# A change to a kernel

A Trainium2 kernel in raw Bass. Each change is traced through the code before it is run; then its result is given, and at the end why.

## The inputs

From the reference program:

~~~python
kernel_name = 'mk_seq_postln_d2_jaxref_r8_6ba805'
~~~

The reference program's inputs, by name, type and shape:

~~~text
L0_attn_inputs: float32 [16, 256, 128]
L0_attn_ln1_g: float32 [128]
L0_attn_ln1_b: float32 [128]
L0_attn_ln2_g: float32 [128]
L0_attn_ln2_b: float32 [128]
L0_attn_tm_mix_k: float32 [128]
L0_attn_tm_mix_v: float32 [128]
L0_attn_tm_mix_r: float32 [128]
L0_attn_tm_Wk: float32 [128, 128]
L0_attn_tm_Wv: float32 [128, 128]
L0_attn_tm_Wr: float32 [128, 128]
L0_attn_time_decay: float32 [128]
L0_attn_time_first: float32 [128]
L0_attn_Wo: float32 [128, 128]
L0_attn_cm_mix_k: float32 [128]
L0_attn_cm_mix_r: float32 [128]
L0_attn_cm_Wk: float32 [128, 512]
L0_attn_cm_Wv: float32 [512, 128]
L0_attn_cm_Wr: float32 [128, 128]
L0_ffn_router_w: float32 [128, 8]
L0_ffn_router_b: float32 [8]
L0_ffn_w1: float32 [8, 128, 1024]
L0_ffn_b1: float32 [8, 1024]
L0_ffn_w2: float32 [8, 512, 128]
L0_ffn_b2: float32 [8, 128]
L1_attn_W_qkv: float32 [128, 384]
L1_attn_qn_w: float32 [128]
L1_attn_kn_w: float32 [128]
L1_attn_W_out: float32 [128, 128]
L1_attn_b_out: float32 [128]
L1_ffn_gamma_x: float32 [128]
L1_ffn_gamma_slot: float32 [128]
L1_ffn_slot_embeds: float32 [8, 64, 128]
L1_ffn_w1: float32 [128, 512]
L1_ffn_w2: float32 [512, 128]
~~~

## The kernel

This version passes the check below. Parts that the changes do not touch are left out, as marked.

~~~python
from contextlib import ExitStack
import concourse.bass as bass
from concourse import mybir
ALU = mybir.AluOpType
ACT = mybir.ActivationFunctionType
F32 = mybir.dt.float32
BF16 = mybir.dt.bfloat16
I32 = mybir.dt.int32
AX = mybir.AxisListType.X
P = 128
U = 2
C_IDENT, C_UPPER, C_BLOCK, C_HEADS = 0, 128, 256, 384
C_FIRST, C_TILE, C_COUNT, C_RESET, C_DIAG, C_END = 400, 408, 448, 480, 736, 752
(V_G1, V_B1, V_G2, V_B2, V_MK, V_MV, V_MR, V_CK, V_CR, V_DECAY, V_FIRST, V_QN, V_N) = range(13)
R_KN, R_BOUT, R_GX, R_GS, R_N = range(5)
class Chain:
    def __init__(self, eng, sem, turn=0, per_turn=0):
        self.eng, self.sem, self.turn, self.per_turn, self.n = eng, sem, turn, per_turn, 0
    def step(self, ins):
        ins.then_inc(self.sem, 1)
        self.n += 1
        return self.n
    def wait(self, n=None):
        n = self.n if n is None else n
        self.eng.wait_ge(self.sem, self.turn * self.per_turn + n if self.per_turn else n)
    def close(self):
        assert self.n == self.per_turn, f"per_turn should be {self.n}"
# ... lines 28 to 30 left out
def two_layer_kernel(nc, x_in, vecs_in, rows_in, consts_in, w, out):
    SEQ, T, D = x_in.shape
    NT = T // P
# ... lines 34 to 39 left out
    XC = XH // P
# ... lines 41 to 43 left out
    SLOTS = w["slots"].shape[0]
    SC = SLOTS // P
    N129 = D + 1
# ... lines 47 to 54 left out
    with ctx:
# ... lines 56 to 68 left out
        def sb(name, shape, dt=F32, scope=ctx):
            return scope.enter_context(nc.sbuf_tensor(name, shape, dt))
        banks = ctx.enter_context(nc.psum_tensor("banks", [P, 8, 512], F32))
        def bank(u, k, lo=0, hi=512):
            return banks[:, 4 * u + k, lo:hi]
        consts = sb("consts", [P, C_END])
# ... lines 75 to 77 left out
        ident = consts[:, C_IDENT:C_IDENT + P]
        ones_bf = sb("ones_bf", [P, P], BF16)
# ... lines 80 to 85 left out
        GC = GLU // P
# ... lines 87 to 94 left out
        ident_bf = sb("ident_bf", [P, P], BF16)
        gx_col = sb("gx_col", [P, 1])
# ... lines 97 to 140 left out
        def bufs(name, shape, dt=F32, scope=rw):
            return [sb(f"{name}{u}", shape, dt, scope) for u in range(U)]
# ... lines 143 to 216 left out
        slots_ready = sem("slots_of_turn_ready", rwkv_sems)
# ... lines 218 to 250 left out
        def bufs(name, shape, dt=F32, scope=ex):
            return [sb(f"{name}{u}", shape, dt, scope) for u in range(U)]
# ... lines 253 to 293 left out
            def step(parts, s, h):
                for u in range(U):
                    if "S" in parts and u < pairs_of(parts, "S"):
                        sp.wait_ge(y_rows_ready[u], s + 2)
                        sp.dma_start(sorted_y[bass.ds((s * U + u) * P, P), :], y_rows[u][:, :]
                                     ).then_inc(y_stored[u], 16)
                    if "W" in parts and not (isinstance(s, int) and (s + 3) * U + u >= USED_TILES):
                        settle(sp, lin_ready[u], s + 2, sp_passed)
                        load_w1(s + 3, (h + 1) % 2, u)
# ... lines 303 to 319 left out
        def experts_tensor(pe):
            def expert_of(turn, u):
                return pe.value_load(tile_expert[0:1, bass.ds(turn * U + u, 1)], min_val=0, max_val=E - 1)
            def step(parts, i, h):
                s = i * 2 + h
                for u in range(U):
                    if "S" in parts and u < pairs_of(parts, "S"):
                        e2 = expert_of(s, u)
                        pe.wait_ge(hidden_ready[u], s + 1)
                        pe.wait_ge(y_rows_ready[u], s + 1)
                        dst = bank(u, 3, 0, D)
                        for c in range(XC):
                            last = pe.matmul(dst, hidden[u][:, c, :], w2[:, bass.ds(e2, 1), c, :].squeeze(1),
                                             start=(c == 0), stop=(c == XC - 1))
                        last.then_inc(down_ready[u], 1)
                    if "F" in parts and u < pairs_of(parts, "F"):
                        parity = (h + 1) % 2
                        pe.wait_ge(w1_loaded[parity][u], (i + (h + 1) // 2) * 16 + 16)
                        pe.wait_ge(xg_cols_ready[u], s + 2)
                        for k, first, done in ((2, XC, gate_in_ready), (1, 0, lin_ready)):
                            for c in range(XC):
                                lo = (first + c) * P
                                last = pe.matmul(bank(u, k, c * P, (c + 1) * P),
                                                 w1[parity][u][:, lo:lo + P], xg_cols[u][:, :],
                                                 start=True, stop=True)
                            last.then_inc(done[u], 1)
                    if u == 0 and "T" in parts:
                        for v in range(U):
                            pe.wait_ge(xg_loaded[h][v], i * 16 + 32)
                            if "F" in parts:
                                pe.wait_ge(xg_cols_ready[v], s + 2)
                            pe.transpose(bank(v, 0, 0, P), xg[h][v][:, :], ident).then_inc(xg_turned[v], 1)
# ... lines 352 to 358 left out
        def experts_scalar(act):
            def step(parts, i, h):
                s = i * 2 + h
                for u in range(U):
                    if "F" in parts and u < pairs_of(parts, "F"):
                        e1 = act.value_load(tile_expert[0:1, bass.ds((s + 1) * U + u, 1)], min_val=0, max_val=E - 1)
                        act.wait_ge(gate_in_ready[u], s + 2)
                        for c in range(XC):
                            act.activation(gate[u][:, c, :], bank(u, 2, c * P, (c + 1) * P), ACT.Sigmoid,
                                           bias=b1_cols[:, bass.ds(e1 * GC + XC + c, 1)]
                                           ).then_inc(gate_ready[u], 1)
                    if "T" in parts:
                        act.wait_ge(xg_turned[u], s + 3)
                        if "F" in parts:
                            act.wait_ge(lin_ready[u], s + 2)
                        act.activation(xg_cols[u][:, :], bank(u, 0, 0, P), ACT.Copy).then_inc(xg_cols_ready[u], 1)
# ... lines 375 to 381 left out
            def step(parts, i, h):
                s = i * 2 + h
                for u in range(U):
                    if "S" in parts and u < pairs_of(parts, "S"):
                        e2 = dve.value_load(tile_expert[0:1, bass.ds(s * U + u, 1)], min_val=0, max_val=E - 1)
                        dve.wait_ge(down_ready[u], s + 1)
                        dve.wait_ge(y_stored[u], s * 16 + 16)
                        dve.tensor_tensor(y_rows[u][:, :], bank(u, 3, 0, D),
                                          b2_rows[:, bass.ds(e2, 1), :].squeeze(1), ALU.add
                                          ).then_inc(y_rows_ready[u], 1)
                    if "F" in parts and u < pairs_of(parts, "F"):
                        e1 = dve.value_load(tile_expert[0:1, bass.ds((s + 1) * U + u, 1)], min_val=0, max_val=E - 1)
                        dve.wait_ge(lin_ready[u], s + 2)
                        for c in range(XC):
                            dve.wait_ge(gate_ready[u], (s + 1) * XC + c + 1)
                            last = dve.scalar_tensor_tensor(hidden[u][:, c, :], bank(u, 1, c * P, (c + 1) * P),
                                                            b1_cols[:, bass.ds(e1 * GC + c, 1)], gate[u][:, c, :],
                                                            ALU.add, ALU.mult)
                        last.then_inc(hidden_ready[u], 1)
# ... lines 401 to 420 left out
            def step(s, h):
                for u in range(U):
                    row = row_of(s + 4, u)
                    settle(pool, xg_turned[u], s + 3, pool_passed)
                    fetch(row, h, u)
# ... lines 426 to 442 left out
        with nc.Block() as block:
# ... lines 444 to 499 left out
            def _(pe):
                def turn(dst, src, done):
                    for j in range(NT):
                        last = pe.transpose(dst[:, j * P:(j + 1) * P], src[:, j, :], ident)
                    last.then_inc(done, 1)
# ... lines 505 to 508 left out
                def step(parts, n, m, c, r):
# ... lines 510 to 567 left out
                    def receptance(u):
                        pe.wait_ge(R["relu_ready"][u], c * 2 + 1)
                        now, before = mixed["cm_Wr"]
                        for j in range(NT):
                            dst = bank(u, 3, j * D, (j + 1) * D)
# ... lines 573 to 577 left out
                    def ranks():
                        pe.wait_ge(chosen_ready, r + 1)
                        pe.wait_ge(R["rc_done"][1], c + 1 if "C" in parts else r + 1)
                        def dst(first):
# ... lines 582 to 648 left out
            def _(act):
                act.wait_ge(vecs_in_sem, 16)
                act.activation(exp_decay[:, :], vec(V_DECAY), ACT.Exp).then_inc(decay_exp, 1)
                def normalise(k, t, u, src, dst):
                    rstd, shift = norms[k][1:]
# ... lines 654 to 657 left out
                    for j in range(NT):
                        act.activation(dst[u][:, j, :], src[u][:, j, :], ACT.Identity,
                                       bias=shift[u][:, j:j + 1], scale=rstd[u][:, j:j + 1]
                                       ).then_inc(R[f"normed{k}_ready"][u], 1)
                def step(parts, n, m, c, r):
                    def below(u, which, sign, offset):
                        act.activation(below_peak[u][:, which, :], delta[u][:, :], ACT.Relu,
                                       bias=offset, scale=sign).then_inc(R["args_ready"][u], 1)
# ... lines 666 to 682 left out
                    def second_columns(u):
                        act.wait_ge(R["turned2"][u], c + 1)
                        act.activation(h2_cols[u][:, 1:T + 1], bank(u, 0, 0, T), ACT.Identity,
                                       bias=vec(V_B2), scale=vec(V_G2)).then_inc(R["h2_ready"][u], 1)
                    def first_columns(u):
                        act.wait_ge(R["turned1"][u], n + 1)
                        act.activation(h1_cols[u][:, 1:T + 1], bank(u, 1, 0, T), ACT.Identity,
                                       bias=vec(V_B1), scale=vec(V_G1)).then_inc(R["h1_ready"][u], 1)
# ... lines 691 to 711 left out
                    if parts == "CR":
                        act.wait_ge(layer1_w_sem, 16 * 5)
                        act.wait_ge(rows_in_sem, 48)
                        for k in range(SC):
                            act.activation(square_junk[:, :], slot_rows[:, k, :], ACT.Square,
                                           accum_out=slot_sq[:, k, 0:1]).then_inc(slot_sq_ready, 1)
# ... lines 718 to 770 left out
            def _(pool):
# ... lines 772 to 787 left out
                def to_rstd(p, k, e, t, u):
                    mean_var, rstd, shift = norms[k]
# ... lines 790 to 798 left out
                def step(parts, n, m, c, r):
# ... lines 800 to 802 left out
                    def find_places(r):
# ... lines 804 to 810 left out
                        half = E // 2
# ... lines 812 to 877 left out
            def _(dve):
# ... lines 879 to 888 left out
                prep.wait()
                prep.step(dve.tensor_tensor(U_PLUS_W, NEG_W, vec(V_FIRST), ALU.add))
                prep.wait()
# ... lines 892 to 902 left out
                def spread(q, k, u, taken):
                    settle(dve, q.sem, q.turn * q.per_turn + taken, vec_passed)
# ... lines 905 to 910 left out
                def exponents(q, u, highest_run):
                    q.wait(highest_run)
# ... lines 913 to 927 left out
                def kept_part(q, m, u, state_run):
                    dve.wait_ge(R["exps_ready"][u], m * 3 + 3)
                    q.wait(state_run)
# ... lines 931 to 933 left out
                def both_parts(q, u, kept):
                    q.wait(kept)
                    return q.step(dve.tensor_tensor(frac[u][:, :, :], frac[u][:, :, :], take[u][:, 0, :, :], ALU.add))
                def multiplied(q, u, both):
                    q.wait(both)
                    return q.step(dve.tensor_tensor(product[u][:, :], frac[u][:, 1, 0:T // 2],
                                                    frac[u][:, 1, T // 2:T], ALU.mult))
                def inverse(q, u, product_run):
                    q.wait(product_run)
# ... lines 943 to 948 left out
                def mixed_values(q, u, received):
                    q.wait(received)
# ... lines 951 to 960 left out
                def best_logit(q):
                    q.wait(2)
                    q.step(dve.tensor_reduce(best[:, :], logits[:, :, :], AX, ALU.max))
                def candidates(q):
                    q.wait(3)
                    q.step(dve.tensor_tensor(candidate[:, :, :], logits[:, :, :],
                                             best[:, :].unsqueeze(2).to_broadcast(wide), ALU.is_ge))
                def preferences(q):
                    q.wait(4)
                    q.step(dve.tensor_tensor(candidate[:, :, :], candidate[:, :, :],
                                             preference.unsqueeze(1).to_broadcast(wide), ALU.mult))
                def first_candidate(q, r):
                    q.wait(5)
                    q.step(dve.tensor_reduce(first_of[:, bass.ds(r * TURN_TILES, TURN_TILES)], candidate[:, :, :], AX, ALU.max))
                def choice(q, r):
                    q.wait(6)
# ... lines 977 to 989 left out
                def own_places(q):
                    dve.wait_ge(places_ready, TURNS)
                    dve.wait_ge(pool_place, (TURNS - 1) * PLACE_STEPS)
                    q.wait(q.step(dve.tensor_tensor(own_place[:, :, :], place[:, 0:TURN_TILES, :],
                                                    chosen[:, 0:TURN_TILES, :], ALU.mult)))
                    q.wait(q.step(dve.tensor_reduce(last_place[:, :], own_place[:, :, :], AX, ALU.add)))
                    dve.tensor_copy(last_slots[:, :], last_place[:, :]).then_inc(slots_ready, 1)
# ... lines 997 to 1013 left out
                def second_sum(q, c, u, gate):
                    dve.wait_ge(R["x01_ready"][u], c + 2)
                    q.wait(gate)
                    return q.step(dve.scalar_tensor_tensor(gated[u][:, :, :], gated[u][:, :, :], 0.5,
                                                           x01[u][:, :, :], ALU.mult, ALU.add))
                def second_stats(q, u, added):
                    q.wait(added)
                    return stats(q, 3, gated, u)
                def step(parts, n, m, c, r):
# ... lines 1023 to 1043 left out
                    if parts == "N":
# ... lines 1045 to 1049 left out
                        prep.wait()
# ... lines 1051 to 1135 left out
                def then(ins):
                    c.wait(c.step(ins))
# ... lines 1138 to 1163 left out
        rwkv_sems.close()
        l1 = ExitStack()
        def bufs(name, shape, dt=F32, scope=l1):
            return [sb(f"{name}{u}", shape, dt, scope) for u in range(U)]
# ... lines 1168 to 1192 left out
        v_rows = bufs("v_rows", [P, NT, N129])
        kv_heads = bufs("kv_heads", [P, D + HEADS])
        norm_inv = bufs("norm_inv", [P, NT, HEADS])
# ... lines 1196 to 1213 stand in the diff
        out_inv = bufs("out_inv", [P, NT])
        final = bufs("final", [P, NT, D])
        ones_set = sem("ones_set", l1)
        mix_read = sem("mix_read", l1)
        wout_read = sem("wout_read", l1)
        vec_a, vec_f, vec_b = pair("vec_a", l1), pair("vec_f", l1), pair("vec_b", l1)
        pool_a, pool_b, pool_e = pair("pool_a", l1), pair("pool_b", l1), pair("pool_e", l1)
# ... lines 1221 to 1233 stand in the diff
        last_looped = STEPS_LOOPED + 1
        STAGES = (("G", 3), ("E", 2), ("A", 1), ("F", 0), ("B", -1), ("C", -2))
        def pipeline(eng, step):
            def place(turn, k):
                return k % 2, turn + k // 2
# ... lines 1239 to 1245 left out
        def live(s):
# ... lines 1247 to 1256 stand in the diff
            def _(sp):
                def step(at, parts):
                    if "C" in parts:
                        u, n = at(-2)
                        sp.wait_ge(S["final_ready"][u], n * NT + NT)
                        sp.dma_start(out_rows[bass.ds(n * 2 + u, 1)].squeeze(0), final[u][:, :, :]
                                     ).then_inc(S["final_stored"][u], 16)
# ... lines 1264 to 1267 left out
            def _(pe):
                def turn(dst, src, u, done):
                    for j in range(NT):
                        last = pe.transpose(dst[:, j * P:(j + 1) * P], src[u][:, j, 0:D], ident)
                    last.then_inc(S[done][u], 1)
                def step(at, parts):
                    a, f, b = "A" in parts, "F" in parts, "B" in parts
                    ua, na = at(1)
                    uf, nf = at(0)
                    ub, nb = at(-1)
                    def keep_busy(times):
                        if not b:
                            for _ in range(times):
                                pe.matmul(banks[:, 7, :], ident, slot_cols[:, :], start=True, stop=True)
                    def hidden_chunks(chunks):
                        for c in chunks:
                            if c >= 2:
                                pe.wait_ge(S["gelu_ready"][ub], nb * HC + c - 1)
                            pe.matmul(banks[:, 6 + c % 2, :], ffn_w1[:, c * P:(c + 1) * P], slots_cols[ub][:, :],
                                      start=True, stop=True).then_inc(S["hid_ready"][ub], 1)
                    def process(slots):
                        for s in slots:
                            for c in range(HC):
                                last = pe.matmul(banks[:, 6, s * D:(s + 1) * D], act_cols[ub][:, c, s * P:(s + 1) * P],
                                                 ffn_w2[:, c, :], start=(c == 0), stop=(c == HC - 1))
                        return last
# ... lines 1294 to 1302 stand in the diff
                        for j in range(NT):
# ... lines 1304 to 1314 stand in the diff
                            pe.wait_ge(S["combine_ready"][ub], nb + 1)
# ... lines 1316 to 1336 stand in the diff
                        turn(banks[:, 0, :], q_rows, ua, "q_turned")
                        for j in range(NT):
                            last = pe.matmul(banks[:, 1, 0:N129], k_rows[ua][:, j, :], v_rows[ua][:, j, :],
# ... lines 1340 to 1343 left out
                    if a:
                        keep_busy(0 if f else 1)
                        pe.wait_ge(S["q_cols_ready"][ua], na * 2 + ua + 1)
                        pe.wait_ge(S["kv_heads_ready"][ua], na * 2 + 2)
                        for j in range(NT):
                            last = pe.matmul(banks[:, 1, j * (D + HEADS):(j + 1) * (D + HEADS)],
                                             q_cols[ua][:, j * P:(j + 1) * P], kv_heads[ua][:, :],
# ... lines 1351 to 1365 stand in the diff
                    if a:
                        keep_busy(0 if f else 1)
                        pe.wait_ge(S["att_rows_ready"][ua], na * 2 + ua + 1)
                        turn(banks[:, 0, :], att, ua, "att_turned")
                    if b:
                        process((1,))
                    if a:
                        keep_busy(1)
                        pe.wait_ge(S["att_cols_ready"][ua], na * 2 + ua + 1)
                        for j in range(NT):
                            last = pe.matmul(banks[:, 1, j * D:(j + 1) * D],
# ... lines 1377 to 1391 stand in the diff
                        pe.wait_ge(S["xb_ready"][ue], ne * NT + NT)
                        turn(banks[:, 0, :], xb, ue, "xb_turned")
                    if f:
                        if a:
                            pe.wait_ge(wout_read, na * 2 + ua + 2)
                        else:
# ... lines 1398 to 1416 stand in the diff
                            for s in range(SC):
                                last = pe.matmul(banks[:, 7, j * N129:(j + 1) * N129],
# ... lines 1419 to 1424 stand in the diff
            def _(act):
                act.wait_ge(layer1_w_sem, 16 * 5)
                def step(at, parts):
                    a, f, b = "A" in parts, "F" in parts, "B" in parts
                    ua, na = at(1)
                    uf, nf = at(0)
                    ub, nb = at(-1)
                    def gelus(chunks):
                        for c in chunks:
# ... lines 1434 to 1442 stand in the diff
                        act.activation(qk_squares[ua][:, :, :], banks[:, 0:2, 0:2 * D], ACT.Square
                                       ).then_inc(S["qk_squared"][ua], 1)
# ... lines 1445 to 1453 stand in the diff
                        act.activation(q_cols[ua][:, :], banks[:, 0, 0:T], ACT.Relu, scale=vec(V_QN)
# ... lines 1455 to 1467 stand in the diff
                        act.wait_ge(S["xb_turned"][ue], ne + 1)
                        act.activation(cols[ue][:, :], banks[:, 0, 0:T], ACT.Copy).then_inc(S["xb_cols_ready"][ue], 1)
                    if f:
# ... lines 1471 to 1483 stand in the diff
                    for j in range(NT):
# ... lines 1485 to 1487 left out
                def step(at, parts):
                    a = "A" in parts
                    ua, na = at(1)
                    def to_rstd(u, var_sem, value, mv, dst, done, c):
                        pool.wait_ge(var_sem, value)
                        c.step(pool.tensor_tensor(dst[u][:, :], mv[u][:, :, 1], eps[:, EPS_LN, 0:NT], ALU.add))
                        c.wait()
                        pool.tensor_tensor(dst[u][:, :], dst[u][:, :], neg_half[:, 0:NT], ALU.pow).then_inc(done, 1)
# ... lines 1496 to 1503 left out
                    if a:
# ... lines 1505 to 1508 left out
                        c.wait()
# ... lines 1510 to 1515 left out
                    if "F" in parts:
                        u, n = at(0)
                        pool.wait_ge(S["xc_ready"][u], n * NT + NT)
# ... lines 1519 to 1523 left out
                    if a:
# ... lines 1525 to 1532 left out
                        c.wait()
                        pool.tensor_tensor(rstd[ua][:, :], var_eps[ua][:, :], neg_half[:, 0:2 * NT], ALU.pow
                                           ).then_inc(S["rstd_a"][ua], 1)
                        c.close()
                for u in range(U):
                    pool.wait_ge(y_stored[u], 16 + 16 * ((USED_TILES + U - 1 - u) // U))
# ... lines 1539 to 1545 stand in the diff
                    dve.sem_inc(S["final_stored"][u], 16)
                    dve.sem_inc(S["mix_added"][u], 1)
                def stats_of(c, src, moments, mean_var, done):
                    for j in range(NT):
                        c.step(dve.bn_stats(moments[:, j, :], src[:, j, :]))
                    settle(dve, c.sem, c.turn * c.per_turn + c.n, vec_passed)
# ... lines 1552 to 1559 left out
                def step(at, parts):
                    a, f, b = "A" in parts, "F" in parts, "B" in parts
                    ua, na = at(1)
# ... lines 1563 to 1573 stand in the diff
                        dve.wait_ge(S["qk_squared"][ua], na + 1)
                        dve.tensor_reduce(qk_sq[ua][:, :].rearrange("p (m j) -> p j m", j=NT),
# ... lines 1576 to 1587 stand in the diff
                        dve.wait_ge(S["v_rows_ready"][ua], na + 1)
                        for j in range(NT):
                            dve.tensor_scalar(q_rows[ua][:, j, :], banks[:, j, 0:D], qk_rms[ua][:, j:j + 1],
                                              None, ALU.mult).then_inc(S["q_rows_ready"][ua], 1)
                        for j in range(NT):
                            ca.step(dve.scalar_tensor_tensor(k_rows[ua][:, j, :], banks[:, j, D:2 * D],
                                                             qk_rms[ua][:, NT + j:NT + j + 1], rows[:, R_KN, :],
                                                             ALU.mult, ALU.mult))
                        ca.wait()
# ... lines 1597 to 1607 stand in the diff
                                          ALU.mult).then_inc(S["kv_heads_ready"][ua], 1)
                        dve.tensor_scalar(kv_heads[ua][:, D:D + HEADS], consts[:, C_HEADS:C_HEADS + HEADS],
                                          banks[:, 1, D:D + 1], None, ALU.mult).then_inc(S["kv_heads_ready"][ua], 1)
                    if "C" in parts:
                        uc, nc_ = at(-2)
                        dve.wait_ge(S["final_stored"][uc], nc_ * 16 + 16)
                        dve.wait_ge(S["rstd_b"][uc], nc_ + 1)
                        normalised(final[uc], summed_b[uc], mean_var_b[uc], rstd_b[uc], S["final_ready"][uc])
                    if a:
                        o = banks[:, 1, 0:NT * (D + HEADS)].rearrange("p (j n) -> p j n", j=NT)
                        dve.wait_ge(S["att_ready"][ua], na * 2 + ua + 1)
                        ca.step(dve.tensor_scalar(norm_inv[ua][:, :, :], o[:, :, D:D + HEADS], 1e-6, None, ALU.add))
                        ca.wait()
                        ca.step(dve.reciprocal(norm_inv[ua][:, :, :], norm_inv[ua][:, :, :]))
                        ca.wait()
                        dve.tensor_tensor(att[ua][:, :, :].rearrange("p j (h d) -> p j h d", d=DH),
# ... lines 1624 to 1629 stand in the diff
                                                  y_got[ue][:, :, :], ALU.add))
                        ce.wait()
# ... lines 1632 to 1640 stand in the diff
                    if a:
                        dve.wait_ge(S["wout_ready"][ua], na * 2 + ua + 1)
                        dve.wait_ge(S["xb_bias_ready"][ua], na + 1)
                        ca.step(dve.tensor_tensor(summed[ua][:, :, :], xb_bias[ua][:, :, :],
                                                  banks[:, 1, 0:T].rearrange("p (j d) -> p j d", d=D), ALU.add))
                        ca.wait()
# ... lines 1647 to 1649 left out
                    if b:
                        dve.wait_ge(S["proc_ready"][ub], nb + 1)
                        dve.tensor_copy(processed[ub][:, :, 0:D], banks[:, 6, :].rearrange("p (s d) -> p s d", d=D)
                                        ).then_inc(S["processed_ready"][ub], 1)
                    if f:
                        dve.wait_ge(S["token_peak_turned"][uf], nf * 2 + uf + 1)
                        dve.tensor_tensor(token_shift[uf][:, :, :],
                                          consts[0:NT, C_DIAG:C_DIAG + NT].unsqueeze(2).to_broadcast([NT, NT, P]),
                                          token_turned[0:NT, :].unsqueeze(1).to_broadcast([NT, NT, P]),
                                          ALU.mult).then_inc(S["token_shift_ready"][uf], 1)
                    if a:
# ... lines 1661 to 1676 stand in the diff
                        dve.wait_ge(S["kept"][ub], nb + 1)
                        cb.step(dve.reciprocal(out_inv[ub][:, :], o[:, :, D]))
                        cb.wait()
                        for j in range(NT):
                            last = dve.scalar_tensor_tensor(summed_b[ub][:, j, :], o[:, j, 0:D], out_inv[ub][:, j:j + 1],
                                                            x_kept[ub][:, j, :], ALU.mult, ALU.add)
                            cb.step(last)
                        cb.wait()
                        dve.sem_inc(mix_read, 1)
                        dve.sem_inc(S["mix_added"][ub], 1)
# ... lines 1687 to 1712 left out
def kernel(**inputs):
# ... lines 1714 to 1726 left out
    consts = give("consts_dram", _constants(_np))
# ... lines 1728 to 1735 left out
~~~

## The check

Each version is built for the chip and then run in the instruction-level simulator with its race detector on. The run must end, and the outputs must be finite and agree with the reference within bounds. A version can fail by a data race, a semaphore race, a deadlock, NaN or inf, wrong values, a read of memory that it has not written, or a refusal by the build. The simulator fills memory that was never written with NaN and refuses most reads of bytes that still belong to an earlier tile.

## Change 1, to the kernel above

~~~diff
--- before.py
+++ after.py
@@ -1196,18 +1196,17 @@
         att = bufs("att", [P, NT, D])
         att_cols = bufs("att_cols", [P, T])
         xc = bufs("xc", [P, NT, D])
-        xn = bufs("xn", [P, NT, N129])
+        xn = bufs("xn", [P, NT, D])
         xn_cols = bufs("xn_cols", [P, T])
-        slot_peak = bufs("slot_peak", [P, SC], BF16)
+        slot_peak = bufs("slot_peak", [P, SC])
+        chunk_peak = bufs("chunk_peak", [P, T], BF16)
         token_peak = bufs("token_peak", [P, NT], BF16)
-        slot_shift = bufs("slot_shift", [SC, SC, P], BF16)
         token_shift = bufs("token_shift", [NT, NT, P], BF16)
-        slot_logits = bufs("slot_logits", [P, SC, T])
-        slot_top = bufs("slot_top", [P, SC])
+        slot_exps = bufs("slot_exps", [P, SC, T])
+        slot_sums = bufs("slot_sums", [P, SC])
         dispatch = bufs("dispatch", [P, NT, SLOTS])
         combine = bufs("combine", [P, SC, T])
         slot_inv = bufs("slot_inv", [P, SC])
-        slots_n = bufs("slots_n", [P, SC, D])
         slots_cols = bufs("slots_cols", [P, SLOTS])
         act_cols = bufs("act_cols", [P, HC, SLOTS])
         processed = bufs("processed", [P, SC, N129])
@@ -1221,13 +1220,13 @@
         vec_e = pair("vec_e", l1)
         names = """idx_ready y_gathered var_a rstd_a var_b rstd_b var_e rstd_e qk_squared kept mix_added xb_ready
             xb_bias_ready xb_turned xb_cols_ready qk_ready qk_sq_ready qk_rms_ready q_rows_ready
-            k_rows_ready v_rows_ready kv_heads_ready xc_ready xn_ready xn_cols_ready by_slot_ready slot_logits_ready
-            token_peak_ready by_token_shifted dispatch_ready token_shift_ready by_slot_shifted combine_ready
-            slots_ready slots_n_ready slots_turned slots_cols_ready hid_ready gelu_ready proc_ready
+            k_rows_ready v_rows_ready kv_heads_ready xc_ready xn_ready xn_cols_ready by_slot_ready slot_exps_ready
+            shares_ready token_peak_ready dispatch_ready token_shift_ready by_slot_shifted combine_ready
+            slots_ready slots_cols_ready hid_ready gelu_ready proc_ready
             processed_ready mix_ready final_ready final_stored""".split()
         S = {n: pair(n, l1) for n in names}
         counted_over_both = """q_turned q_cols_ready kv_sum_ready att_ready att_rows_ready att_turned att_cols_ready wout_ready
-            xn_turned slot_peak_ready slot_peak_turned slot_shift_ready by_token_ready token_peak_turned""".split()
+            xn_turned slot_peak_ready chunk_peak_ready chunk_peak_turned shares_turned token_peak_turned""".split()
         for n in counted_over_both:
             S[n] = [sem(n, l1)] * U
         STEPS_LOOPED = 2 * ((SEQ - 5) // 2)
@@ -1247,10 +1246,10 @@
             return "".join(part for part, k in STAGES if 0 <= s + k < SEQ)
         def tile_of(u, n):
             return bass.ds((n * 2 + u) * NT, NT)
-        LT, L = banks[:, 2:4, :], banks[:, 4:6, :]
+        LT = banks[:, 2:4, :]
         def by_slot(s):
             return banks[:, 2 + s // 2, (s % 2) * T:(s % 2 + 1) * T]
-        peak_turned = banks[:, 5, 0:P // 2].bitcast(BF16)
+        peak_turned = banks[:, 5, 0:T // 2].bitcast(BF16)
         token_turned = banks[:, 1, 0:P // 2].bitcast(BF16)
         with nc.Block() as block:
             @block.sync
@@ -1294,9 +1293,7 @@
                     if f:
                         keep_busy(2)
                         pe.wait_ge(S["xn_ready"][uf], nf * NT + NT)
-                        if b:
-                            pe.wait_ge(S["slots_n_ready"][ub], nb + 1)
-                        turn(banks[:, 4, :], xn, uf, "xn_turned")
+                        turn(banks[:, 5, :], xn, uf, "xn_turned")
                     if a:
                         pe.wait_ge(S["xb_cols_ready"][ua], na + 1)
                         pe.wait_ge(wout_read, na * 2 + ua + 1)
@@ -1304,11 +1301,6 @@
                             last = pe.matmul(banks[:, j, 0:3 * D], cols[ua][:, j * P:(j + 1) * P], w_qkv[:, :],
                                              start=True, stop=True)
                         last.then_inc(S["qk_ready"][ua], 1)
-                    if b:
-                        pe.wait_ge(S["slots_n_ready"][ub], nb + 1)
-                        for s in range(SC):
-                            last = pe.transpose(banks[:, 6, s * P:(s + 1) * P], slots_n[ub][:, s, :], ident)
-                        last.then_inc(S["slots_turned"][ub], 1)
                     if f:
                         pe.wait_ge(S["xn_cols_ready"][uf], nf + 1)
                         if b:
@@ -1316,21 +1308,13 @@
                         for s in range(SC):
                             last = pe.matmul(by_slot(s), slot_cols[:, s * P:(s + 1) * P], xn_cols[uf][:, :],
                                              start=(s % 2 == 0), stop=False, skip_group_check=True)
-                            if s % 2:
-                                last.then_inc(S["by_slot_ready"][uf], 1)
+                        last.then_inc(S["by_slot_ready"][uf], 1)
                     if b:
                         pe.wait_ge(S["slots_cols_ready"][ub], nb + 1)
                         pe.wait_ge(mix_read, nb * 2 + ub + 1)
-                        hidden_chunks((0, 1))
-                    if f:
-                        keep_busy(1)
-                        pe.wait_ge(S["slot_peak_ready"][uf], nf * 2 + uf + 1)
-                        pe.transpose(peak_turned[0:SC, :], slot_peak[uf][:, :], ident_bf[:, :]
-                                     ).then_inc(S["slot_peak_turned"][uf], 1)
-                    if b:
-                        hidden_chunks((2,))
+                        hidden_chunks((0, 1, 2))
                     if a:
-                        keep_busy(2 if f else 4)
+                        keep_busy(3 if f else 4)
                         pe.wait_ge(S["q_rows_ready"][ua], na * NT + NT)
                         pe.wait_ge(S["k_rows_ready"][ua], na + 1)
                         pe.wait_ge(S["v_rows_ready"][ua], na + 1)
@@ -1351,15 +1335,11 @@
                                              start=True, stop=True)
                         last.then_inc(S["att_ready"][ua], 1)
                     if f:
-                        pe.wait_ge(S["slot_shift_ready"][uf], nf * 2 + uf + 1)
-                        pe.wait_ge(S["slot_logits_ready"][uf], nf * SC + SC)
+                        pe.wait_ge(S["chunk_peak_ready"][uf], nf * 2 + uf + 1)
                         for j in range(NT):
-                            for s in range(SC):
-                                last = pe.matmul(banks[:, 4 + j, s * P:(s + 1) * P],
-                                                 slot_logits[uf][:, s, j * P:(j + 1) * P], ident,
-                                                 is_transpose=True, start=(s == 0), stop=False,
-                                                 skip_group_check=True)
-                        last.then_inc(S["by_token_ready"][uf], 1)
+                            last = pe.transpose(peak_turned[:, j * P:(j + 1) * P],
+                                                chunk_peak[uf][:, j * P:(j + 1) * P], ident_bf[:, :])
+                        last.then_inc(S["chunk_peak_turned"][uf], 1)
                     if b:
                         pe.wait_ge(S["gelu_ready"][ub], nb * HC + HC)
                         process((0,))
@@ -1377,15 +1357,16 @@
                                              att_cols[ua][:, j * P:(j + 1) * P], w_out[:, :],
                                              start=True, stop=True)
                         last.then_inc(S["wout_ready"][ua], 1)
+                    if b:
+                        process((2, 3)).then_inc(S["proc_ready"][ub], 1)
                     if f:
+                        pe.wait_ge(S["shares_ready"][uf], nf * 2 + 2)
                         pe.wait_ge(S["token_peak_ready"][uf], nf + 1)
                         for j in range(NT):
-                            last = pe.matmul(banks[:, 4 + j, :], ones_bf[0:SC, :],
-                                             slot_shift[uf][:, :, :].rearrange("c s p -> c (s p)"),
-                                             start=False, stop=True, skip_group_check=True)
-                        last.then_inc(S["by_token_shifted"][uf], 1)
-                    if b:
-                        process((2, 3)).then_inc(S["proc_ready"][ub], 1)
+                            for s in range(SC):
+                                last = pe.transpose(banks[:, 4 + j, s * P:(s + 1) * P],
+                                                    slot_exps[uf][:, s, j * P:(j + 1) * P], ident)
+                        last.then_inc(S["shares_turned"][uf], 1)
                     ue, ne = at(2)
                     if "E" in parts:
                         keep_busy(8 if not a else 2 if not f else 0)
@@ -1398,19 +1379,6 @@
                             pe.wait_ge(wout_read, SEQ + 1)
                         pe.transpose(token_turned[0:NT, :], token_peak[uf][:, :], ident_bf[:, :]
                                      ).then_inc(S["token_peak_turned"][uf], 1)
-                        pe.wait_ge(S["dispatch_ready"][uf], nf * NT + NT)
-                        for s in range(SC):
-                            dst = banks[:, 4 + s // 2, P + (s % 2) * N129:P + (s % 2 + 1) * N129]
-                            for j in range(NT):
-                                last = pe.matmul(dst, dispatch[uf][:, j, s * P:(s + 1) * P], xn[uf][:, j, :],
-                                                 start=(j == 0), stop=(j == NT - 1))
-                        last.then_inc(S["slots_ready"][uf], 1)
-                        pe.wait_ge(S["token_shift_ready"][uf], nf + 1)
-                        shift = token_shift[uf][:, :, :].rearrange("c j p -> c (j p)")
-                        for s in range(SC):
-                            last = pe.matmul(by_slot(s), ones_bf[0:NT, :], shift,
-                                             start=False, stop=True, skip_group_check=True)
-                        last.then_inc(S["by_slot_shifted"][uf], 1)
                     if b:
                         pe.wait_ge(S["processed_ready"][ub], nb + 1)
                         for j in range(NT):
@@ -1419,6 +1387,18 @@
                                                  combine[ub][:, s, j * P:(j + 1) * P], processed[ub][:, s, :],
                                                  start=(s == 0), stop=(s == SC - 1))
                         last.then_inc(S["mix_ready"][ub], 1)
+                    if f:
+                        pe.wait_ge(S["token_shift_ready"][uf], nf + 1)
+                        shift = token_shift[uf][:, :, :].rearrange("c j p -> c (j p)")
+                        for s in range(SC):
+                            last = pe.matmul(by_slot(s), ones_bf[0:NT, :], shift,
+                                             start=False, stop=True, skip_group_check=True)
+                        last.then_inc(S["by_slot_shifted"][uf], 1)
+                        pe.wait_ge(S["dispatch_ready"][uf], nf * NT + NT)
+                        for j in range(NT):
+                            last = pe.matmul(banks[:, 4, :], xn[uf][:, j, :], dispatch[uf][:, j, :],
+                                             start=(j == 0), stop=(j == NT - 1))
+                        last.then_inc(S["slots_ready"][uf], 1)
                 pe.wait_ge(layer1_w_sem, 16 * 5)
                 pipeline(pe, step)
             @block.scalar
@@ -1434,9 +1414,16 @@
                             act.wait_ge(S["hid_ready"][ub], nb * HC + c + 1)
                             act.activation(act_cols[ub][:, c, :], banks[:, 6 + c % 2, :], ACT.Gelu
                                            ).then_inc(S["gelu_ready"][ub], 1)
+                    def slot_exponentials(chunks):
+                        act.wait_ge(S["slot_peak_ready"][uf], nf * 2 + uf + 1)
+                        act.wait_ge(S["chunk_peak_ready"][uf], nf * 2 + uf + 1)
+                        for s in chunks:
+                            act.activation(slot_exps[uf][:, s, :], by_slot(s), ACT.Exp,
+                                           bias=slot_peak[uf][:, s:s + 1], accum_out=slot_sums[uf][:, s:s + 1]
+                                           ).then_inc(S["slot_exps_ready"][uf], 1)
                     if f:
                         act.wait_ge(S["xn_turned"][uf], nf * 2 + uf + 1)
-                        act.activation(xn_cols[uf][:, :], banks[:, 4, 0:T], ACT.Identity, scale=gx_col[:, 0:1]
+                        act.activation(xn_cols[uf][:, :], banks[:, 5, 0:T], ACT.Identity, scale=gx_col[:, 0:1]
                                        ).then_inc(S["xn_cols_ready"][uf], 1)
                     if a:
                         act.wait_ge(S["qk_ready"][ua], na + 1)
@@ -1445,9 +1432,6 @@
                         act.activation(v_rows[ua][:, :, 0:D], banks[:, 0:2, 2 * D:3 * D], ACT.Copy
                                        ).then_inc(S["v_rows_ready"][ua], 1)
                     if b:
-                        act.wait_ge(S["slots_turned"][ub], nb + 1)
-                        act.activation(slots_cols[ub][:, :], banks[:, 6, :], ACT.Identity, scale=gx_col[:, 0:1]
-                                       ).then_inc(S["slots_cols_ready"][ub], 1)
                         gelus((0, 1, 2))
                     if a:
                         act.wait_ge(S["q_turned"][ua], na * 2 + ua + 1)
@@ -1455,13 +1439,16 @@
                                        ).then_inc(S["q_cols_ready"][ua], 1)
                     if b:
                         gelus((3,))
+                    if f:
+                        slot_exponentials((0, 1))
                     if a:
                         act.wait_ge(S["att_turned"][ua], na * 2 + ua + 1)
                         act.activation(att_cols[ua][:, :], banks[:, 0, 0:T], ACT.Copy).then_inc(S["att_cols_ready"][ua], 1)
                     if f:
-                        act.wait_ge(S["by_token_shifted"][uf], nf + 1)
+                        slot_exponentials((2, 3))
+                        act.wait_ge(S["shares_turned"][uf], nf * 2 + uf + 1)
                         for j in range(NT):
-                            act.activation(dispatch[uf][:, j, :], banks[:, 4 + j, :], ACT.Exp
+                            act.activation(dispatch[uf][:, j, :], banks[:, 4 + j, :], ACT.Copy
                                            ).then_inc(S["dispatch_ready"][uf], 1)
                     if "E" in parts:
                         ue, ne = at(2)
@@ -1471,13 +1458,15 @@
                         act.wait_ge(S["by_slot_shifted"][uf], nf + 1)
                         act.activation(combine[uf][:, :, :].rearrange("p (b c) t -> p b (c t)", b=2), LT, ACT.Exp
                                        ).then_inc(S["combine_ready"][uf], 1)
+                        act.wait_ge(S["slots_ready"][uf], nf + 1)
+                        act.activation(slots_cols[uf][:, :], banks[:, 4, :], ACT.Identity, scale=gx_col[:, 0:1]
+                                       ).then_inc(S["slots_cols_ready"][uf], 1)
                 act.wait_ge(gx_sem, 16)
                 pipeline(act, step)
             @block.gpsimd
             def _(pool):
                 for u in range(U):
                     pool.memset(v_rows[u][:, :, D:D + 1], 1.0).then_inc(ones_set, 1)
-                    pool.memset(xn[u][:, :, D:D + 1], 1.0).then_inc(ones_set, 1)
                     pool.memset(processed[u][:, :, D:D + 1], 1.0).then_inc(ones_set, 1)
                 def gather(u, n):
                     settle(pool, S["idx_ready"][u], n + 1, pool_passed)
@@ -1539,7 +1528,7 @@
                 pipeline(pool, step)
             @block.vector
             def _(dve):
-                dve.wait_ge(ones_set, 3 * U)
+                dve.wait_ge(ones_set, 2 * U)
                 dve.sem_inc(mix_read, 1)
                 dve.sem_inc(wout_read, 1)
                 for u in range(U):
@@ -1563,11 +1552,19 @@
                     uf, nf = at(0)
                     ub, nb = at(-1)
                     ca = Chain(dve, vec_a[ua], na, 7)
-                    cf = Chain(dve, vec_f[uf], nf, 1)
+                    cf = Chain(dve, vec_f[uf], nf, 2)
                     cb = Chain(dve, vec_b[ub], nb, 5)
                     e = "E" in parts
                     ue, ne = at(2)
                     ce = Chain(dve, vec_e[ue], ne, 3)
+                    def normalised_shares(half):
+                        chunks = slice(2 * half, 2 * half + 2)
+                        dve.wait_ge(S["slot_exps_ready"][uf], nf * SC + 2 * half + 2)
+                        cf.step(dve.reciprocal(slot_inv[uf][:, chunks], slot_sums[uf][:, chunks]))
+                        cf.wait()
+                        dve.tensor_tensor(slot_exps[uf][:, chunks, :], slot_exps[uf][:, chunks, :],
+                                          slot_inv[uf][:, chunks].unsqueeze(2).to_broadcast([P, 2, T]), ALU.mult
+                                          ).then_inc(S["shares_ready"][uf], 1)
                     if "G" in parts:
                         indices(*at(3))
                     if a:
@@ -1576,12 +1573,9 @@
                                           qk_squares[ua][:, :, :].rearrange("p j (m d) -> p j m d", d=D),
                                           AX, ALU.add).then_inc(S["qk_sq_ready"][ua], 1)
                     if f:
-                        for s in range(SC):
-                            dve.wait_ge(S["by_slot_ready"][uf], nf * 2 + s // 2 + 1)
-                            dve.tensor_scalar(slot_logits[uf][:, s, :], by_slot(s), 1.0, -3e38, ALU.mult, ALU.max,
-                                              accum_out=slot_top[uf][:, s:s + 1]).then_inc(S["slot_logits_ready"][uf], 1)
-                        dve.wait_ge(S["slot_logits_ready"][uf], nf * SC + SC)
-                        dve.tensor_scalar(slot_peak[uf][:, :], slot_top[uf][:, :], -1.0, None, ALU.mult
+                        dve.wait_ge(S["by_slot_ready"][uf], nf + 1)
+                        dve.tensor_reduce(slot_peak[uf][:, :].rearrange("p (b c) -> p b c", b=2),
+                                          LT.rearrange("p b (c t) -> p b c t", t=T), AX, ALU.max, negate=True
                                           ).then_inc(S["slot_peak_ready"][uf], 1)
                     if a:
                         dve.wait_ge(S["qk_rms_ready"][ua], na + 1)
@@ -1597,11 +1591,8 @@
                         dve.tensor_scalar(k_rows[ua][:, :, :], k_rows[ua][:, :, :], 0.0, None, ALU.max
                                           ).then_inc(S["k_rows_ready"][ua], 1)
                     if f:
-                        dve.wait_ge(S["slot_peak_turned"][uf], nf * 2 + uf + 1)
-                        dve.tensor_tensor(slot_shift[uf][:, :, :],
-                                          consts[0:SC, C_DIAG:C_DIAG + SC].unsqueeze(2).to_broadcast([SC, SC, P]),
-                                          peak_turned[0:SC, :].unsqueeze(1).to_broadcast([SC, SC, P]),
-                                          ALU.mult).then_inc(S["slot_shift_ready"][uf], 1)
+                        dve.tensor_reduce(chunk_peak[uf][:, :], LT.rearrange("p b (c t) -> p t (b c)", t=T),
+                                          AX, ALU.max).then_inc(S["chunk_peak_ready"][uf], 1)
                     if a:
                         dve.wait_ge(S["kv_sum_ready"][ua], na * 2 + ua + 1)
                         dve.tensor_tensor(kv_heads[ua][:, 0:D], consts[:, C_BLOCK:C_BLOCK + D], banks[:, 1, 0:D],
@@ -1624,6 +1615,8 @@
                                           o[:, :, 0:D].rearrange("p j (h d) -> p j h d", d=DH),
                                           norm_inv[ua][:, :, :].unsqueeze(3).to_broadcast([P, NT, HEADS, DH]),
                                           ALU.mult).then_inc(S["att_rows_ready"][ua], 1)
+                    if f:
+                        normalised_shares(0)
                     if e:
                         dve.wait_ge(S["y_gathered"][ue], ne * 16 * NT + 16 * NT)
                         ce.step(dve.tensor_tensor(summed_e[ue][:, :, :], xa[:, tile_of(ue, ne), :],
@@ -1632,9 +1625,10 @@
                         stats_of(ce, summed_e[ue], moments_e[ue], mean_var_e[ue], S["var_e"][ue])
                         ce.close()
                     if f:
-                        dve.wait_ge(S["by_token_ready"][uf], nf * 2 + uf + 1)
-                        dve.tensor_reduce(token_peak[uf][:, :], L, AX, ALU.max, negate=True
-                                          ).then_inc(S["token_peak_ready"][uf], 1)
+                        normalised_shares(1)
+                        dve.wait_ge(S["chunk_peak_turned"][uf], nf * 2 + uf + 1)
+                        dve.tensor_reduce(token_peak[uf][:, :], peak_turned.rearrange("p (j s) -> p j s", j=NT),
+                                          AX, ALU.max, negate=True).then_inc(S["token_peak_ready"][uf], 1)
                     if e:
                         dve.wait_ge(S["rstd_e"][ue], ne + 1)
                         normalised(xb[ue], summed_e[ue], mean_var_e[ue], rstd_e[ue], S["xb_ready"][ue])
@@ -1661,16 +1655,6 @@
                         dve.wait_ge(S["rstd_a"][ua], na + 1)
                         normalised(xn[ua], summed[ua], mean_var[ua], rstd[ua], S["xn_ready"][ua], NT)
                         normalised(xc[ua], summed[ua], mean_var[ua], rstd[ua], S["xc_ready"][ua])
-                    if f:
-                        s = banks[:, 4:6, P:P + 2 * N129].rearrange("p b (c n) -> p b c n", n=N129)
-                        inv = slot_inv[uf][:, :].rearrange("p (b c) -> p b c", b=2)
-                        dve.wait_ge(S["slots_ready"][uf], nf + 1)
-                        cf.step(dve.reciprocal(inv, s[:, :, :, D]))
-                        cf.wait()
-                        dve.tensor_tensor(slots_n[uf][:, :, :].rearrange("p (b c) d -> p b c d", b=2),
-                                          s[:, :, :, 0:D], inv.unsqueeze(3).to_broadcast([P, 2, 2, D]), ALU.mult
-                                          ).then_inc(S["slots_n_ready"][uf], 1)
-                        cf.close()
                     if b:
                         o = banks[:, 7, 0:NT * N129].rearrange("p (j n) -> p j n", n=N129)
                         dve.wait_ge(S["mix_ready"][ub], nb + 1)
~~~

### Trace

1. Hunks in order.
 - Buffers: `xn` narrows to D. `chunk_peak`, `slot_exps` and `slot_sums` appear, `slot_peak` becomes F32, and `slot_shift`, `slot_logits`, `slot_top` and `slots_n` go.
 - Semaphore names: `slot_exps_ready`, `shares_ready` (pairs) and `chunk_peak_ready`, `chunk_peak_turned`, `shares_turned` (one over both u) appear.
 - `L` is dropped; `peak_turned` is 256 bf16 in bank 5.
 - PE: xn turns into bank 5, the slots_n transposes go, and `by_slot_ready` rises once per turn. Hidden chunks 0 to 2 are joined, and chunk_peak turns into bank 5. Shares turn into banks 4 and 5, the mix moves ahead of the shift, and slots accumulate in bank 4.
 - ACT: `slot_exponentials`, dispatch by Copy, and `slots_cols` at the end of the F part.
 - Pool: one memset per u is dropped. DVE waits `2 * U`.
 - DVE: `cf` has 2 per turn, with `normalised_shares`, two reductions over LT and a new token_peak. The slots_n block is gone.

2. Shapes. `by_slot` puts two T-wide chunks in a 512-column bank and SC is four chunks, so T=256, NT=2, SLOTS=512. Per u, the buffers gain 512 B (chunk_peak) and 8 B, and lose 1024 B (slot_shift), 2048 B (slots_n) and 8 B (xn). Space shrinks. The pairs lose four names and gain two; the shared list swaps three for three.

3. Memset count. Two memsets per u remain (v_rows, processed), so 4 increments meet `2 * U` = 4. Does anything still read column D of xn? The turn takes `0:D`, and the slots matmul takes `xn[uf][:, j, :]`, now exactly D wide. The body of `normalised` is left out; its other targets `xb`, `xc` and `final` are D wide.

4. Arithmetic of dispatch. ACT computes exp(logit + slot_peak), where slot_peak is the negated maximum over t, with `accum_out` into slot_sums. DVE multiplies by the reciprocal. The transpose of `slot_exps[:, s, j*P:]` gives [token, slot] at column s*P, and Copy moves it to dispatch. `xn[:, j, :]` as stationary (K=token, M=D) with dispatch moving (N=512) gives [D, slot], summed over j with start at j=0. The gx scale per partition then matches D. This is the same softmax average that the ones column produced.

5. Arithmetic of combine. `LT.rearrange("p b (c t) -> p t (b c)")` has b step 512 and c step 256, so (b c) is one step of 256 with count 4. chunk_peak[slot, t] is the maximum over chunks. Each 128-column transpose gives [token, slot p], and "p (j s) -> p j s" reduced over s gives [P, NT], negated. Is bf16 rounding harmful? The same token shift enters every slot's exponent of that token, and `processed`'s ones column divides it out. A max reduction into bf16 already exists for token_peak.

6. PSUM transposes. The bf16 output has 128 elements at unit step from byte 0 and byte 256 of bank 5: pairs fill whole aligned words, which the Trainium skill's PSUM page requires. That page also says a narrow transpose clears the bank's bits and overwrites. Nothing accumulates in bank 5 across it. Banks 2 and 3: start at s=0 and s=2 clears, s=1 and s=3 overwrite clear bits, and the shift with start=False adds. No other PE write touches those banks between.

7. Do ACT and DVE collide in banks 2 and 3? DVE reads for slot_peak, then for chunk_peak. ACT waits both `slot_peak_ready` and `chunk_peak_ready` at nf*2+uf+1 before its first Exp. PE's shift write comes after `shares_ready` at nf*2+2. The second increment there follows `slot_exps_ready` at nf*4+4, so all four Exps have read. Closed.

8. Bank 5 round trip. xn turned → ACT reads (`xn_cols_ready`) → by_slot → chunk_peak → PE transposes → DVE token_peak → PE waits `token_peak_ready` → shares turned → ACT Copy j=1 → PE waits `dispatch_ready` at nf*2+2. Only then comes the next step's xn turn into bank 5. Every hand-over has a wait, so the deleted `slots_n_ready` wait is not needed there.

9. Bank 4. Shares j=0 → Copy → `dispatch_ready` → slots matmul → `slots_ready` → ACT slots_cols. The next write is the next step's shares transpose, where b holds because the previous step had F. PE passes `slots_cols_ready[ub]` at nb+1 before the hidden chunks, well ahead of it.

10. Banks 6 and 7. The slot transposes no longer use bank 6. Hidden chunk 0 writes it after the previous step's `processed_ready` wait; chunk 1 writes bank 7 after `mix_read`. Chunk 2 waits `gelu_ready` nb*4+1, so bank 6 has been read. A removed keep_busy only drops dummy writes to bank 7.

11. xn reuse, with DVE's own `slots_ready` wait gone. At step s=5, F used xn[1] and PE's slots matmul is the last PE work. At s=6 DVE writes xn[ua]=xn[1]. ACT waited `slots_ready[1]` before slots_cols; PE at s=6 waits `slots_cols_ready[1]`, and later increments `wout_ready`, which DVE waits before summed and xn. A full semaphore path exists, independent of queue order.

12. Other reuse two steps apart.
 - slot_exps: ACT waited `shares_turned` last turn.
 - slot_sums and slot_inv: the same chain runs through shares_ready.
 - chunk_peak: DVE waited `chunk_peak_turned`.
 - dispatch: ACT waited `slots_ready`.
 - slots_cols[uf]: its readers are the previous step's four hidden chunks, and ACT's four gelus waited `hid_ready`.
 - token_shift: its last reader, the shift, precedes this turn's by_slot, which DVE waited.

13. Within a turn, ACT writes chunks 2 and 3 while DVE scales 0 and 1: disjoint bytes in slot_exps and slot_sums. The reciprocal at cf n=1 waits turn*2+1, and at n=2 turn*2+2. For nf=0 these are 1, 2; for nf=3 they are 7, 8. Two steps per turn match per_turn 2; dropping `close` removes only an assertion. The tensor_tensor follows `cf.wait()`, so the same-engine read is ordered as the VectorE page demands.

14. Deadlock, full step. PE hidden 2 needs gelu 0; ACT reaches it after qk_ready, already issued. ACT Exp(0,1) needs chunk_peak, which DVE issues before `kv_sum_ready`. DVE att_rows precede shares(0), so PE can turn att, and ACT makes att_cols before Exp(2,3). DVE shares(1) and token_peak precede its `wout_ready` wait. PE needs only att_cols for wout, then signals `proc_ready`, then waits for shares. ACT copies dispatch before `xb_turned`; DVE made xb earlier. PE token turn waits `wout_read`, from DVE's sum, then mix waits `processed_ready`, which DVE serves before token_shift. The shift then frees ACT's combine, and slots frees slots_cols. No cycle.

15. Edges. First F step: b is false, and no slots_cols wait is made. The last F step without A uses `wout_read` SEQ+1. The following B-only step finds slots_cols_ready at nb+1. Shared counters rise once per F step by one engine, so nf*2+uf+1 is exact: step 0 gives 1, step 5 gives 6.

16. Weighing. No fault was found. The riskiest new access is DVE overwriting xn after its own slots_ready wait was removed; it closes through `act.wait_ge(S["slots_ready"][uf], nf + 1)` and `pe.wait_ge(S["slots_cols_ready"][ub], nb + 1)`. Residual doubt lies in the builder's treatment of the merged (b c) view and the left-out `normalised`. The forecast is a pass.

Verdict before the run: it passes the check (chance of passing: 87 in 100).

### Result

The version passed the check. It also gave the right result on a Trainium2 chip.

## Why change 1 passed

A near version failed with a data race:

~~~text
PsumBankConflict: PSUM bank conflict (core 0): DVE READ(banks) and the earlier Activation READ(banks) both use PSUM bank 2, partitions 0-31, and nothing orders them: the earlier instruction is Activation instruction #572 and engine DVE is only synchronized with Activation instructions through #569.
Prior Instruction I-5294 : ACT Activation out=[dt.float32@slot_exps0_set+256:[[1024, 128], [1, 256]], dt.float32@slot_sums0_set+1:[[4, 128], [1, 1]]] in=[dt.float32@banks_set+1280:[[4096, 128], [1, 256]], dt.float32@slot_peak0_set+1:[[4, 128], [1, 1]], 1, 0] func=ActivationFunctionType.Exp  update:S[slot_exps_ready0]++1
[cut]
~~~

From that version to this one:

~~~diff
--- before.py
+++ after.py
@@ -1417,4 +1417,5 @@
                     def slot_exponentials(chunks):
                         act.wait_ge(S["slot_peak_ready"][uf], nf * 2 + uf + 1)
+                        act.wait_ge(S["chunk_peak_ready"][uf], nf * 2 + uf + 1)
                         for s in chunks:
                             act.activation(slot_exps[uf][:, s, :], by_slot(s), ACT.Exp,
@@ -1590,4 +1591,7 @@
                         dve.tensor_scalar(k_rows[ua][:, :, :], k_rows[ua][:, :, :], 0.0, None, ALU.max
                                           ).then_inc(S["k_rows_ready"][ua], 1)
+                    if f:
+                        dve.tensor_reduce(chunk_peak[uf][:, :], LT.rearrange("p b (c t) -> p t (b c)", t=T),
+                                          AX, ALU.max).then_inc(S["chunk_peak_ready"][uf], 1)
                     if a:
                         dve.wait_ge(S["kv_sum_ready"][ua], na * 2 + ua + 1)
@@ -1596,7 +1600,4 @@
                         dve.tensor_scalar(kv_heads[ua][:, D:D + HEADS], consts[:, C_HEADS:C_HEADS + HEADS],
                                           banks[:, 1, D:D + 1], None, ALU.mult).then_inc(S["kv_heads_ready"][ua], 1)
-                    if f:
-                        dve.tensor_reduce(chunk_peak[uf][:, :], LT.rearrange("p b (c t) -> p t (b c)", t=T),
-                                          AX, ALU.max).then_inc(S["chunk_peak_ready"][uf], 1)
                     if "C" in parts:
                         uc, nc_ = at(-2)
~~~

The fragile spot is the pair of PSUM banks under `LT`. DVE reads them twice, for `slot_peak` and for `chunk_peak`, and ACT reads them through `by_slot(s)` in each Exp of `slot_exponentials`. The Trainium skill's PSUM page gives the rule: two engines must not access one bank and quadrant at once, reads against reads included.

This version keeps the rule with `act.wait_ge(S["chunk_peak_ready"][uf], nf * 2 + uf + 1)` before the first Exp. `chunk_peak_ready` is raised by the second DVE reduction, so both DVE reads are complete by then.

The near version waited only for `slot_peak_ready`, so ACT could start while the `chunk_peak` reduction was still to come. The message shows ACT #572 reading `banks_set+1280`, which is 2*512 + 256: bank 2, chunk 1, with output `slot_exps0_set+256`. DVE was synchronized with ACT only through #569. The DVE instruction is cut from the message; it is likely the `chunk_peak` reduction.

The added wait creates the order. Moving the reduction ahead of the `kv_sum_ready` wait lets ACT be released earlier; the wait with the old placement was not run. Afterwards the shift write into banks 2 and 3 follows `shares_ready` at nf*2+2, hence all four Exps.

The trace in hindsight. The forecast was right. Step 7 decided it: it quoted both ACT waits and closed the bank 2 and 3 overlap that the near version ran into. Recounted: the second half's `slot_exps_ready` wait is nf*4+4, the `cf` values for nf=3 are 7 and 8, and the shared counter target at step 5 is 6. Step 16 ranked the reuse of `xn` as riskiest, although the near version's run points to the banks of step 7. Step 3 touched the left-out body of `normalised`, and step 16 kept a doubt about the merged `(b c)` view. The result settles both for this kernel: the build accepted the view, and the run was right in the simulator and on the chip.

To carry over. When a change makes two engines read the same PSUM bank, check that the second engine waits for the last read of the first, not just for the value it consumes, because reads against reads collide too.
